# Graph-attention layer: reworked preamble (normalisation split over two engines, target factors computed on TensorE and by biased exponentials) and reworked last output group

A Trainium2 kernel in raw Bass, reviewed for correctness before it was run.

## The reference

~~~python
import numpy as np
import jax
import jax.numpy as jnp
def _softmax(x, axis=-1):
    return jax.nn.softmax(x, axis=axis)
def _gelu(x):
    return jax.nn.gelu(x, approximate=True)
def _silu(x):
    return jax.nn.silu(x)
def _sigmoid(x):
    return jax.nn.sigmoid(x)
def _layernorm(x, axis=-1, eps=1e-05):
    m = jnp.mean(x, axis=axis, keepdims=True)
    v = jnp.var(x, axis=axis, keepdims=True)
    return (x - m) / jnp.sqrt(v + eps)
def _scatter_add(tgt, idx, src, axis=0):
    return tgt.at[idx].add(src)
def _segment_sum(src, seg, n):
    return jax.ops.segment_sum(src, seg, n)
kernel_name = 'mk_adj_preln_d1_adj_r2_539ac5'
def setup_inputs(seed: int=0):
    np.random.seed(seed)
    _w = jnp.asarray
    def _rec_inputs():
        import jax
        import jax.numpy as jnp
        _gk = jax.random.key(seed)
        x = -0.0002928 + 1 * jax.random.normal(jax.random.fold_in(_gk, 1), (4096, 256), jnp.float32)
        _a = jax.random.bernoulli(jax.random.fold_in(_gk, 2), 0.00390625, (4096, 4096))
        adj = _a.astype(jnp.int32)
        return (x, adj)
    x, adj = _rec_inputs()
    def _L0_gnn_setup():
        import jax, jax.numpy as jnp
        import numpy as np
        N = 4096
        IN_F = 256
        OUT_F = 256
        ALPHA = 0.2
        NEG_INF = -9000000000000000.0
        key = jax.random.key(seed)
        k1, k2, k3, k4, k5 = jax.random.split(key, 5)
        x = jax.random.normal(k1, (N, IN_F), dtype=jnp.float32)
        adj = jax.random.randint(k2, (N, N), 0, 2, dtype=jnp.int32)
        W = jax.random.normal(k3, (OUT_F, IN_F), dtype=jnp.float32) / np.sqrt(IN_F)
        a1 = jax.random.normal(k4, (OUT_F,), dtype=jnp.float32) / np.sqrt(2 * OUT_F)
        a2 = jax.random.normal(k5, (OUT_F,), dtype=jnp.float32) / np.sqrt(2 * OUT_F)
        return {'x': x, 'adj': adj, 'W': W, 'a1': a1, 'a2': a2}
    _L0_gnn_all = _L0_gnn_setup()
    _L0_gnn_in = {k: v for k, v in _L0_gnn_all.items() if k in ('W', 'a1', 'a2')}
    del _L0_gnn_all
    return {'x': x, 'adj': adj, 'L0_gnn_W': _L0_gnn_in['W'], 'L0_gnn_a1': _L0_gnn_in['a1'], 'L0_gnn_a2': _L0_gnn_in['a2']}
def reference(x, adj, L0_gnn_W, L0_gnn_a1, L0_gnn_a2):
    import jax
    import jax.numpy as jnp
    def _L0_gnn_ref(x, adj, W, a1, a2):
        import jax, jax.numpy as jnp
        import numpy as np
        N = 4096
        IN_F = 256
        OUT_F = 256
        ALPHA = 0.2
        NEG_INF = -9000000000000000.0
        h = x @ W.T
        src = h @ a1
        dst = h @ a2
        e = jax.nn.leaky_relu(src[:, None] + dst[None, :], negative_slope=ALPHA)
        e = jnp.where(adj == 0, jnp.float32(NEG_INF), e)
        attention = jax.nn.softmax(e, axis=1)
        h_prime = attention @ h
        return h_prime
    h = jnp.maximum(_layernorm(x, axis=-1), 0.0)
    x = x + _L0_gnn_ref(h, adj, L0_gnn_W, L0_gnn_a1, L0_gnn_a2)
    return x
_drawn_inputs = setup_inputs
def setup_inputs(seed=0):
    import zlib
    import numpy as np
    out = dict(_drawn_inputs(seed))
    spreads = {}
    factors = {'L0_gnn_a1': 4.192}
    for name, (base, spread) in spreads.items():
        noise = np.random.default_rng([zlib.crc32(name.encode()), seed]).standard_normal(out[name].shape)
        drawn = base * np.exp(spread * noise) if base else spread * noise
        out[name] = jnp.asarray(drawn.astype(out[name].dtype))
    for name, factor in factors.items():
        out[name] = (out[name] * factor).astype(out[name].dtype)
    return out
~~~

## The kernel before

This version passed the check below.

~~~python
import concourse.bass as bass
from concourse import mybir
from contextlib import ExitStack
def gat_layer(nc, x, adj_t, w, w_t, a1, a2, out):
    fp32, fp16, u32 = mybir.dt.float32, mybir.dt.float16, mybir.dt.uint32
    ALU, ACT, AX = mybir.AluOpType, mybir.ActivationFunctionType, mybir.AxisListType
    P = 128
    N, F = x.shape
    T = N // P
    KC = F // P
    FW = F + 2
    FD = F + 1
    EPS = 1e-5
    RB = 8
    NG = T // RB
    WG = RB * P
    HALF = RB // 2
    U = 8
    Q = T // U
    R = 4
    AHEAD = 2
    XB = 4
    CW = 512
    CB = CW // P
    HN_UP = 2.0 ** 11
    W_UP = 2.0 ** 15
    P_UP = 2.0 ** 15
    V_DOWN = 2.0 ** -15
    B_UP = 2.0 ** 14
    DEN_OVER_NUM = B_UP * V_DOWN / (HN_UP * W_UP * V_DOWN * V_DOWN)
    ctx = ExitStack()
    with ctx:
        def sb(name, shape, dt=fp32):
            return ctx.enter_context(nc.sbuf_tensor(name, shape, dt))
        def sem(name):
            return ctx.enter_context(nc.semaphore(name))
        x_sb = sb("x_sb", [P, T, F])
        h_sb = sb("h_sb", [P, T, FW])
        v_sb = sb("v_sb", [P, T, 2, F + 2], fp16)
        c_row = sb("c_row", [P, N])
        adj_sb = sb("adj_sb", [P, R, WG], u32)
        p_sb = sb("p_sb", [P, R, WG])
        p_hi = sb("p_hi", [P, R, WG], fp16)
        p_lo = sb("p_lo", [P, R, WG], fp16)
        rows_sb = sb("rows_sb", [P, RB, FD])
        ident = sb("ident", [P, P])
        ones = sb("ones", [P, P])
        w_nat = sb("w_nat", [P, KC, F])
        w_f = sb("w_f", [P, KC, FW])
        w_hi = sb("w_hi", [P, KC, FW], fp16)
        w_lo = sb("w_lo", [P, KC, FW], fp16)
        a_sb = sb("a_sb", [P, KC, 2])
        squares = sb("squares", [P, KC, F])
        sumsq = sb("sumsq", [P, 2])
        norms = sb("norms", [P, 2])
        inv_norms = sb("inv_norms", [P, 2])
        w_scale = sb("w_scale", [P, 2])
        sd_scale = sb("sd_scale", [P, 1])
        den_scale = sb("den_scale", [P, 1])
        stats = sb("stats", [P, T, nc.vector.BN_STATS_DIM])
        moments = sb("moments", [P, T, 2])
        eps_sb = sb("eps_sb", [P, 1])
        std = sb("std", [P, T])
        rstd = sb("rstd", [P, T])
        hn_sb = sb("hn_sb", [P, R, F])
        hnt_hi = sb("hnt_hi", [P, R, F], fp16)
        hnt_lo = sb("hnt_lo", [P, R, F], fp16)
        d_part = sb("d_part", [P, 1])
        d_one = sb("d_one", [1, 1])
        d_max = sb("d_max", [P, 1])
        t_col = sb("t_col", [P, T])
        dd_col = sb("dd_col", [P, T])
        c_col = sb("c_col", [P, T])
        g_col = sb("g_col", [P, T])
        b_col = sb("b_col", [P, T])
        bq_col = sb("bq_col", [P, T])
        diag = sb("diag", [P, CB, P])
        den = sb("den", [P, T])
        inv_den = sb("inv_den", [P, T])
        c_turned = sb("c_turned", [T, P])
        c_flat = nc.dram_tensor("c_flat", [T, P], fp32, kind="Internal").ap()
        ps = ctx.enter_context(nc.psum_tensor("ps", [P, 8, 512], fp32))
        bank_w, bank_d, bank_c = 0, 1, 2
        bank_t, bank_h = 4, 6
        x_loaded = [sem(f"x_loaded{m}") for m in range(T // XB)]
        w_loaded = sem("w_loaded")
        adj_loaded = [sem(f"adj_loaded{u}") for u in range(R)]
        consts_ready = sem("consts_ready")
        dve_step = sem("dve_step")
        wa_done = sem("wa_done")
        sumsq_ready = sem("sumsq_ready")
        sumsq_summed = sem("sumsq_summed")
        norms_ready = sem("norms_ready")
        w_split = sem("w_split")
        stats_ready = sem("stats_ready")
        moments_ready = sem("moments_ready")
        rstd_ready = sem("rstd_ready")
        std_ready = sem("std_ready")
        hn_ready = sem("hn_ready")
        hn_turned = sem("hn_turned")
        hnt_hi_ready = sem("hnt_hi_ready")
        hnt_lo_ready = sem("hnt_lo_ready")
        h_done = sem("h_done")
        h_kept = sem("h_kept")
        d_part_ready = sem("d_part_ready")
        d_turned = sem("d_turned")
        d_one_ready = sem("d_one_ready")
        d_spread = sem("d_spread")
        t_ready = sem("t_ready")
        factors_ready = sem("factors_ready")
        b_ready = sem("b_ready")
        diag_ready = sem("diag_ready")
        c_spread = sem("c_spread")
        c_kept = sem("c_kept")
        v_hi_ready = sem("v_hi_ready")
        v_lo_ready = sem("v_lo_ready")
        weights_ready = sem("weights_ready")
        p_hi_ready = sem("p_hi_ready")
        p_lo_ready = sem("p_lo_ready")
        slot_free = sem("slot_free")
        rows_done = sem("rows_done")
        rows_kept = sem("rows_kept")
        den_ready = sem("den_ready")
        inv_den_ready = sem("inv_den_ready")
        out_ready = sem("out_ready")
        rows_free = sem("rows_free")
        c_all_turned = sem("c_all_turned")
        c_turned_kept = sem("c_turned_kept")
        c_flat_stored = sem("c_flat_stored")
        c_row_loaded = sem("c_row_loaded")
        out_stored = [sem(f"out_stored{k}") for k in range(RB)]
        x_v = x.rearrange("(t p) f -> p t f", p=P)
        w_v = w.rearrange("(c p) k -> p c k", p=P)
        w_tv = w_t.rearrange("(c p) o -> p c o", p=P)
        out_v = out.rearrange("(t p) f -> p t f", p=P)
        edges = adj_t.bitcast(u32)
        block = ctx.enter_context(nc.Block())
        @block.sync
        def _(sp):
            sp.dma_start(x_sb[:, 0:XB, :], x_v[:, 0:XB, :]).then_inc(x_loaded[0], 16)
            sp.dma_start(w_nat[:], w_v).then_inc(w_loaded, 16)
            sp.dma_start(w_f[:, :, 0:F], w_tv).then_inc(w_loaded, 16)
            for n, a in enumerate((a1, a2)):
                sp.dma_start(a_sb[:, :, n], a.rearrange("(c p) -> p c", p=P),
                             allow_slow_non_contiguous=True).then_inc(w_loaded, 16)
            for m in range(1, T // XB):
                sp.dma_start(x_sb[:, m * XB:(m + 1) * XB, :], x_v[:, m * XB:(m + 1) * XB, :])\
                  .then_inc(x_loaded[m], 16)
            def load_edges(u, t, g):
                sp.dma_start(adj_sb[:, u % R, :], edges[bass.ds(t * P, P), bass.ds(g * WG, WG)])\
                  .then_inc(adj_loaded[u % R], 16)
            def load_tiles(g, q, first):
                for u in range(U):
                    if u >= R or not first:
                        sp.wait_ge(weights_ready, g * T + q * U + (u - R + 1))
                    load_edges(u, q * U + u, g)
            load_tiles(0, 0, True)
            sp.wait_ge(c_turned_kept, 1)
            sp.dma_start(c_flat, c_turned[:]).then_inc(c_flat_stored, 16)
            sp.wait_ge(c_flat_stored, 16)
            sp.dma_start(c_row[:, WG:N], c_flat.rearrange("t p -> (t p)")[WG:N].partition_broadcast(P))\
              .then_inc(c_row_loaded, 16)
            with sp.Fori(1, Q) as q:
                load_tiles(0, q, False)
            with sp.Fori(1, NG) as g:
                with sp.Fori(0, Q) as q:
                    load_tiles(g, q, False)
        @block.gpsimd
        def _(pool):
            nc.gpsimd.memset(ones[:], 1.0).then_inc(consts_ready, 1)
            nc.gpsimd.memset(eps_sb[:], EPS / HN_UP ** 2).then_inc(consts_ready, 1)
            pool.wait_ge(consts_ready, 2)
            nc.gpsimd.affine_select(out=ident[:], in_=ones[:], compare_op=ALU.is_equal, fill=0.0,
                                    base=0, pattern=[[-1, P]], channel_multiplier=1).then_inc(consts_ready, 1)
            pool.sem_inc(rows_free, RB)
            for t in range(T):
                if t % XB == 0:
                    pool.wait_ge(rstd_ready, t // XB + 1)
                if t >= R:
                    pool.wait_ge(hn_turned, t - R + 1)
                nc.gpsimd.tensor_scalar(hn_sb[:, t % R, :], x_sb[:, t, :], moments[:, t, 0:1], rstd[:, t:t + 1],
                                        ALU.subtract, ALU.mult).then_inc(hn_ready, 1)
            with pool.Fori(0, NG) as g:
                for k in range(RB):
                    pool.wait_ge(out_ready, g * RB + (k + 1))
                    pool.dma_start(out_v[:, bass.ds(g * RB + k, 1), :], rows_sb[:, k:k + 1, 0:F])\
                        .then_inc(out_stored[k], 16)
                for k in range(RB):
                    pool.wait_ge(out_stored[k], g * 16 + 16)
                    pool.sem_inc(rows_free, 1)
        @block.scalar
        def _(act):
            act.wait_ge(sumsq_summed, 1)
            nc.scalar.activation(norms[:], ps[:, bank_w, 8:10], ACT.Sqrt).then_inc(norms_ready, 1)
            def std_of(m):
                act.wait_ge(moments_ready, (m + 1) * XB)
                nc.scalar.activation(std[:, m * XB:(m + 1) * XB], moments[:, m * XB:(m + 1) * XB, 1], ACT.Sqrt,
                                     bias=eps_sb[:, 0:1], scale=HN_UP ** -2).then_inc(std_ready, 1)
            def keep_h(t):
                act.wait_ge(h_done, t + 1)
                nc.scalar.activation(h_sb[:, t, :], ps[:, bank_h + t % 2, 0:FW], ACT.Copy).then_inc(h_kept, 1)
            act.wait_ge(consts_ready, 2)
            std_of(0)
            std_of(1)
            for t in range(T):
                act.wait_ge(hn_turned, t + 1)
                if t >= R:
                    act.wait_ge(h_done, t - R + 1)
                nc.scalar.activation(hnt_hi[:, t % R, :], ps[:, bank_t + t % 2, 0:F], ACT.Relu).then_inc(hnt_hi_ready, 1)
                if t >= 1:
                    keep_h(t - 1)
                if t % XB == XB - 1 and t // XB + 2 < T // XB:
                    std_of(t // XB + 2)
            keep_h(T - 1)
            act.wait_ge(t_ready, 1)
            nc.scalar.activation(c_col[:], t_col[:], ACT.Exp, scale=-0.8).then_inc(factors_ready, 1)
            act.wait_ge(t_ready, 2)
            nc.scalar.activation(g_col[:], dd_col[:], ACT.Exp, scale=0.8).then_inc(factors_ready, 1)
            nc.scalar.activation(b_col[:], dd_col[:], ACT.Exp, scale=0.2).then_inc(factors_ready, 1)
            for m in range(WG // CW):
                act.wait_ge(c_spread, m + 1)
                nc.scalar.activation(c_row[:, m * CW:(m + 1) * CW], ps[:, bank_c + m, :], ACT.Copy).then_inc(c_kept, 1)
            act.wait_ge(c_all_turned, 1)
            nc.scalar.activation(c_turned[:], ps[0:T, bank_w, 0:P], ACT.Copy).then_inc(c_turned_kept, 1)
            def split_hi(u, n):
                act.wait_ge(weights_ready, n + (u + 1))
                act.wait_ge(slot_free, n + (u + 1))
                nc.scalar.activation(p_hi[:, u % R, :], p_sb[:, u % R, :], ACT.Copy, scale=P_UP)\
                    .then_inc(p_hi_ready, 1)
            def keep_rows(g):
                for k in range(RB):
                    act.wait_ge(rows_free, g * RB + (k + 1))
                    act.wait_ge(rows_done, g * RB + (k + 1))
                    nc.scalar.activation(rows_sb[:, k, :], ps[:, k, 0:FD], ACT.Copy).then_inc(rows_kept, 1)
            act.wait_ge(b_ready, 1)
            with act.Fori(0, Q) as q:
                for u in range(U):
                    t = q * U + u
                    nc.scalar.activation(v_sb[:, bass.ds(t, 1), 0, 0:F], h_sb[:, bass.ds(t, 1), 0:F], ACT.Copy,
                                         scale=bq_col[:, bass.ds(t, 1)]).then_inc(v_hi_ready, 1)
                    split_hi(u, q * U)
            with act.Fori(1, NG) as g:
                for u in range(U):
                    if u == AHEAD:
                        keep_rows(g - 1)
                    split_hi(u, g * T)
                with act.Fori(1, Q) as q:
                    for u in range(U):
                        split_hi(u, g * T + q * U)
            keep_rows(NG - 1)
        @block.vector
        def _(dve):
            steps = [0]
            def link(instruction):
                steps[0] += 1
                instruction.then_inc(dve_step, 1)
                dve.wait_ge(dve_step, steps[0])
            def moments_of(t):
                if t % XB == 0:
                    dve.wait_ge(x_loaded[t // XB], 16)
                nc.vector.bn_stats(stats[:, t, :], x_sb[:, t, :]).then_inc(stats_ready, 1)
            def gather(t):
                dve.wait_ge(stats_ready, t + 1)
                nc.vector.bn_aggr(moments[:, t, :], stats[:, t, :]).then_inc(moments_ready, 1)
            def rstd_of(m):
                dve.wait_ge(std_ready, m + 1)
                nc.vector.reciprocal(rstd[:, m * XB:(m + 1) * XB], std[:, m * XB:(m + 1) * XB]).then_inc(rstd_ready, 1)
            def split_hn_lo(t):
                dve.wait_ge(hnt_hi_ready, t + 1)
                nc.vector.scalar_tensor_tensor(out=hnt_lo[:, t % R, :], in0=ps[:, bank_t + t % 2, 0:F], scalar=0.0,
                                               in1=hnt_hi[:, t % R, :], op0=ALU.max, op1=ALU.subtract)\
                    .then_inc(hnt_lo_ready, 1)
            for t in range(2 * XB):
                moments_of(t)
                if t >= 1:
                    gather(t - 1)
            gather(2 * XB - 1)
            dve.wait_ge(w_loaded, 64)
            dve.wait_ge(wa_done, 1)
            nc.vector.tensor_tensor_reduce(out=squares[:], in0=w_f[:, :, 0:F], in1=w_f[:, :, 0:F], scale=1.0, scalar=0.0,
                                           op0=ALU.mult, op1=ALU.add, accum_out=sumsq[:, 0:1])
            link(nc.vector.tensor_copy(w_f[:, :, F:FW], ps[:, bank_w, 0:2 * KC].rearrange("p (c n) -> p c n", c=KC)))
            nc.vector.tensor_tensor_reduce(out=squares[:, :, 0:2], in0=w_f[:, :, F:FW], in1=w_f[:, :, F:FW], scale=1.0,
                                           scalar=0.0, op0=ALU.mult, op1=ALU.add,
                                           accum_out=sumsq[:, 1:2]).then_inc(sumsq_ready, 1)
            dve.wait_ge(norms_ready, 1)
            link(nc.vector.tensor_scalar(norms[:], norms[:], 1e-15, None, ALU.max))
            link(nc.vector.reciprocal(inv_norms[:], norms[:]))
            link(nc.vector.tensor_scalar(w_scale[:], inv_norms[:], W_UP, None, ALU.mult))
            nc.vector.tensor_scalar(sd_scale[:], norms[:, 1:2], 1.0 / (HN_UP * W_UP), None, ALU.mult)
            link(nc.vector.tensor_scalar(den_scale[:], inv_norms[:, 0:1], 1.0 / 8.0, None, ALU.mult))
            for n, (a, b) in enumerate(((0, F), (F, FW))):
                link(nc.vector.tensor_scalar(w_hi[:, :, a:b], w_f[:, :, a:b], w_scale[:, n:n + 1], None, ALU.mult))
                last = nc.vector.scalar_tensor_tensor(out=w_lo[:, :, a:b], in0=w_f[:, :, a:b], scalar=w_scale[:, n:n + 1],
                                                      in1=w_hi[:, :, a:b], op0=ALU.mult, op1=ALU.subtract)
            last.then_inc(w_split, 1)
            rstd_of(0)
            for t in range(T):
                if t + 2 * XB < T:
                    moments_of(t + 2 * XB)
                if t >= 1:
                    split_hn_lo(t - 1)
                if t + 2 * XB < T:
                    gather(t + 2 * XB)
                if t % XB == XB - 1 and t + 1 < T:
                    rstd_of(t // XB + 1)
            split_hn_lo(T - 1)
            dve.wait_ge(h_kept, T)
            link(nc.vector.tensor_reduce(d_part[:], h_sb[:, :, F + 1], AX.X, ALU.max))
            nc.vector.tensor_scalar(d_part[:], d_part[:], sd_scale[:, 0:1], None, ALU.mult).then_inc(d_part_ready, 1)
            dve.wait_ge(d_turned, 1)
            nc.vector.tensor_reduce(d_one[:], ps[0:1, bank_d, 0:P], AX.X, ALU.max).then_inc(d_one_ready, 1)
            nc.vector.tensor_scalar(t_col[:], h_sb[:, :, F], sd_scale[:, 0:1], None, ALU.mult)
            nc.vector.tensor_scalar(dd_col[:], h_sb[:, :, F + 1], sd_scale[:, 0:1], None, ALU.mult)
            dve.wait_ge(d_spread, 1)
            link(nc.vector.tensor_copy(d_max[:], ps[:, bank_d, P:P + 1]))
            nc.vector.tensor_scalar(t_col[:], t_col[:], d_max[:, 0:1], 0.0, ALU.add, ALU.max).then_inc(t_ready, 1)
            nc.vector.tensor_scalar(dd_col[:], dd_col[:], d_max[:, 0:1], None, ALU.subtract).then_inc(t_ready, 1)
            def diagonals(tiles):
                nc.vector.tensor_tensor(diag[:], ident[:, :].unsqueeze(1).to_broadcast([P, CB, P]),
                                        c_col[:, tiles].unsqueeze(2).to_broadcast([P, CB, P]), ALU.mult)\
                    .then_inc(diag_ready, 1)
            dve.wait_ge(factors_ready, 1)
            dve.wait_ge(consts_ready, 3)
            diagonals(slice(0, CB))
            dve.wait_ge(c_spread, 1)
            diagonals(slice(CB, 2 * CB))
            dve.wait_ge(factors_ready, 3)
            nc.vector.tensor_scalar(bq_col[:], b_col[:], V_DOWN, None, ALU.mult).then_inc(b_ready, 1)
            link(nc.vector.tensor_scalar(v_sb[:, :, 0, F], b_col[:], B_UP, None, ALU.mult))
            link(nc.vector.scalar_tensor_tensor(out=v_sb[:, :, 1, F], in0=b_col[:], scalar=B_UP, in1=v_sb[:, :, 0, F],
                                                op0=ALU.mult, op1=ALU.subtract))
            def edge_weights(u, t, loads, g):
                dve.wait_ge(adj_loaded[u % R], loads)
                nc.vector.scalar_tensor_tensor(out=p_sb[:, u % R, :], in0=c_row[:, bass.ds(g * WG, WG)],
                                               scalar=g_col[:, bass.ds(t, 1)], in1=adj_sb[:, u % R, :],
                                               op0=ALU.max, op1=ALU.min).then_inc(weights_ready, 1)
            def split_lo(u, n):
                dve.wait_ge(p_hi_ready, n + (u + 1))
                nc.vector.scalar_tensor_tensor(out=p_lo[:, u % R, :], in0=p_sb[:, u % R, :], scalar=P_UP,
                                               in1=p_hi[:, u % R, :], op0=ALU.mult, op1=ALU.subtract)\
                    .then_inc(p_lo_ready, 1)
            def values_lo(t):
                dve.wait_ge(v_hi_ready, t + 1)
                nc.vector.scalar_tensor_tensor(out=v_sb[:, bass.ds(t, 1), 1, 0:F], in0=h_sb[:, bass.ds(t, 1), 0:F],
                                               scalar=bq_col[:, bass.ds(t, 1)], in1=v_sb[:, bass.ds(t, 1), 0, 0:F],
                                               op0=ALU.mult, op1=ALU.subtract).then_inc(v_lo_ready, 1)
            def inverses(g, half):
                a = half * HALF
                dve.wait_ge(rows_kept, g * RB + (a + HALF))
                nc.vector.tensor_scalar(den[:, bass.ds(g * RB + a, HALF)], rows_sb[:, a:a + HALF, F], den_scale[:, 0:1],
                                        None, ALU.mult).then_inc(den_ready, 1)
                dve.wait_ge(den_ready, g * 2 + (half + 1))
                nc.vector.reciprocal(inv_den[:, bass.ds(g * RB + a, HALF)], den[:, bass.ds(g * RB + a, HALF)])\
                    .then_inc(inv_den_ready, 1)
                dve.wait_ge(inv_den_ready, g * 2 + (half + 1))
            def rows_out(g, k):
                b = g * RB + k
                nc.vector.scalar_tensor_tensor(out=rows_sb[:, k:k + 1, 0:F], in0=rows_sb[:, k:k + 1, 0:F],
                                               scalar=inv_den[:, bass.ds(b, 1)], in1=x_sb[:, bass.ds(b, 1), :],
                                               op0=ALU.mult, op1=ALU.add).then_inc(out_ready, 1)
            def tiles_group0(q, first):
                for u in range(U):
                    edge_weights(u, q * U + u, q * 32 + 16 * (u // R + 1), 0)
                    values_lo(q * U + u)
                    if u > 0 or not first:
                        split_lo(u - 1, q * U)
            def tiles(g, q, first):
                for u in range(U):
                    edge_weights(u, q * U + u, g * (32 * Q) + q * 32 + 16 * (u // R + 1), g)
                    if u > 0 or not first:
                        split_lo(u - 1, g * T + q * U)
                    if first and AHEAD < u <= AHEAD + RB // 2:
                        if (u - AHEAD - 1) % 2 == 0:
                            inverses(g - 1, (u - AHEAD - 1) // 2)
                        for k in range(2 * (u - AHEAD - 1), 2 * (u - AHEAD)):
                            rows_out(g - 1, k)
            dve.wait_ge(c_kept, WG // CW)
            tiles_group0(0, True)
            with dve.Fori(1, Q) as q:
                tiles_group0(q, False)
            split_lo(U - 1, T - U)
            dve.wait_ge(c_row_loaded, 16)
            with dve.Fori(1, NG) as g:
                tiles(g, 0, True)
                with dve.Fori(1, Q) as q:
                    tiles(g, q, False)
                split_lo(U - 1, g * T + (T - U))
            for half in range(2):
                inverses(NG - 1, half)
                for k in range(half * HALF, (half + 1) * HALF):
                    rows_out(NG - 1, k)
        @block.tensor
        def _(pe):
            pe.sem_inc(slot_free, R)
            pe.wait_ge(w_loaded, 64)
            for c in range(KC):
                for o in range(KC):
                    last = nc.tensor.matmul(ps[:, bank_w, 2 * c:2 * c + 2], w_nat[:, o, c * P:(c + 1) * P], a_sb[:, o, :],
                                            start=(o == 0), stop=(o == KC - 1))
            last.then_inc(wa_done, 1)
            pe.wait_ge(consts_ready, 1)
            pe.wait_ge(sumsq_ready, 1)
            nc.tensor.matmul(ps[:, bank_w, 8:10], ones[:], sumsq[:], start=True, stop=True).then_inc(sumsq_summed, 1)
            def turn(t):
                pe.wait_ge(hn_ready, t + 1)
                if t >= 2:
                    pe.wait_ge(hnt_lo_ready, t - 1)
                for c in range(KC):
                    last = nc.tensor.transpose(ps[:, bank_t + t % 2, c * P:(c + 1) * P],
                                               hn_sb[:, t % R, c * P:(c + 1) * P], ident[:])
                last.then_inc(hn_turned, 1)
            def project(t):
                pe.wait_ge(hnt_hi_ready, t + 1)
                if t >= 2:
                    pe.wait_ge(h_kept, t - 1)
                o = ps[:, bank_h + t % 2, 0:FW]
                for c in range(KC):
                    a = hnt_hi[:, t % R, c * P:(c + 1) * P]
                    nc.tensor.matmul(o, a, w_hi[:, c, :], start=(c == 0), stop=False)
                    nc.tensor.matmul(o, a, w_lo[:, c, :], start=False, stop=False)
                pe.wait_ge(hnt_lo_ready, t + 1)
                for c in range(KC):
                    last = nc.tensor.matmul(o, hnt_lo[:, t % R, c * P:(c + 1) * P], w_hi[:, c, :],
                                            start=False, stop=(c == KC - 1))
                last.then_inc(h_done, 1)
            pe.wait_ge(consts_ready, 3)
            pe.wait_ge(w_split, 1)
            turn(0)
            for t in range(T):
                if t + 1 < T:
                    turn(t + 1)
                project(t)
            pe.wait_ge(d_part_ready, 1)
            nc.tensor.transpose(ps[0:1, bank_d, 0:P], d_part[:], ident[:]).then_inc(d_turned, 1)
            pe.wait_ge(d_one_ready, 1)
            nc.tensor.matmul(ps[:, bank_d, P:P + 1], ones[0:1, :], d_one[:], start=True, stop=True).then_inc(d_spread, 1)
            def spread_c(bank, chunks):
                pe.wait_ge(diag_ready, chunks)
                nc.tensor.matmul(ps[:, bank, :], ones[:], diag[:], start=True, stop=True).then_inc(c_spread, 1)
            for m in range(WG // CW):
                spread_c(bank_c + m, m + 1)
            nc.tensor.transpose(ps[0:T, bank_w, 0:P], c_col[:], ident[:]).then_inc(c_all_turned, 1)
            def sums(u, t, n, g, first, last):
                hi, lo = p_hi[:, u % R, :], p_lo[:, u % R, :]
                def product(k, part, v, start, stop):
                    return nc.tensor.matmul(ps[:, k, 0:FD], part[:, k * P:(k + 1) * P], v_sb[:, bass.ds(t, 1), v, 0:FD],
                                            start=start, stop=stop, skip_group_check=True)
                pe.wait_ge(p_hi_ready, n + (u + 1))
                if last:
                    pe.wait_ge(p_lo_ready, n + (u + 1))
                    for k in range(RB):
                        product(k, hi, 0, False, False)
                        product(k, hi, 1, False, False)
                        product(k, lo, 0, False, True).then_inc(rows_done, 1)
                    pe.wait_ge(rows_done, (g + 1) * RB)
                    pe.sem_inc(slot_free, 1)
                    return
                for k in range(RB):
                    if first and g is not None:
                        pe.wait_ge(rows_kept, (g - 1) * RB + (k + 1))
                    product(k, hi, 0, first, False)
                    product(k, hi, 1, False, False)
                pe.wait_ge(p_lo_ready, n + (u + 1))
                for k in range(RB):
                    done = product(k, lo, 0, False, False)
                done.then_inc(slot_free, 1)
            def tiles(g, q, first, last):
                for u in range(U):
                    if g is None:
                        pe.wait_ge(v_lo_ready, q * U + (u + 1))
                    n = q * U if g is None else g * T + q * U
                    sums(u, q * U + u, n, 0 if g is None and last else g, first and u == 0, last and u == U - 1)
            def group(g):
                tiles(g, 0, True, False)
                with pe.Fori(1, Q - 1) as q:
                    tiles(g, q, False, False)
                tiles(g, Q - 1, False, True)
            pe.wait_ge(c_turned_kept, 1)
            group(None)
            with pe.Fori(1, NG) as g:
                group(g)
def kernel(x, adj, L0_gnn_W, L0_gnn_a1, L0_gnn_a2):
    import numpy as np
    import concourse.bacc as bacc
    from concourse.bass_utils import run_bass_kernel_spmd as run
    w = np.asarray(L0_gnn_W)
    arrays = {
        "x": np.ascontiguousarray(x),
        "adj_t": np.ascontiguousarray(np.asarray(adj).T),
        "w": np.ascontiguousarray(w),
        "w_t": np.ascontiguousarray(w.T),
        "a1": np.ascontiguousarray(L0_gnn_a1),
        "a2": np.ascontiguousarray(L0_gnn_a2),
    }
    nc = bacc.Bacc("TRN2", target_bir_lowering=False, num_devices=1)
    args = [nc.dram_tensor(name, a.shape, mybir.dt.from_np(a.dtype), kind="ExternalInput").ap()
            for name, a in arrays.items()]
    out = nc.dram_tensor("out", arrays["x"].shape, mybir.dt.float32, kind="ExternalOutput").ap()
    gat_layer(nc, *args, out)
    return run(nc, [arrays], core_ids=[0]).results[0]["out"]
~~~

## The change

The change shortens the serial stretches before and after the main edge loop. Normalisation moves from GpSimd to VectorE (even tiles) and ScalarE (odd tiles). The target logits of the first 1024 nodes are spread over all partitions by fp16 matmuls against a column-replicated weight, so the diagonal products disappear, and scale and shift are folded into the Exp activations. At the end, each group's last two source tiles are finished bank by bank, and VectorE normalises the last group straight out of PSUM while SP stores it.

~~~diff
--- before.py
+++ after.py
@@ -19,10 +19,10 @@
     Q = T // U
     R = 4
     AHEAD = 2
     XB = 4
-    CW = 512
-    CB = CW // P
+    CT = 512 // P
+    CW = CT * P
     HN_UP = 2.0 ** 11
     W_UP = 2.0 ** 15
     P_UP = 2.0 ** 15
     V_DOWN = 2.0 ** -15
@@ -54,34 +54,34 @@
         sumsq = sb("sumsq", [P, 2])
         norms = sb("norms", [P, 2])
         inv_norms = sb("inv_norms", [P, 2])
         w_scale = sb("w_scale", [P, 2])
-        sd_scale = sb("sd_scale", [P, 1])
+        w1_hi = sb("w1_hi", [P, KC, P], fp16)
+        w1_lo = sb("w1_lo", [P, KC, P], fp16)
+        exp_scale = sb("exp_scale", [P, 3])
+        exp_bias = sb("exp_bias", [P, 2])
         den_scale = sb("den_scale", [P, 1])
         stats = sb("stats", [P, T, nc.vector.BN_STATS_DIM])
         moments = sb("moments", [P, T, 2])
         eps_sb = sb("eps_sb", [P, 1])
         std = sb("std", [P, T])
         rstd = sb("rstd", [P, T])
+        shift = sb("shift", [P, T])
         hn_sb = sb("hn_sb", [P, R, F])
         hnt_hi = sb("hnt_hi", [P, R, F], fp16)
         hnt_lo = sb("hnt_lo", [P, R, F], fp16)
         d_part = sb("d_part", [P, 1])
         d_one = sb("d_one", [1, 1])
-        d_max = sb("d_max", [P, 1])
-        t_col = sb("t_col", [P, T])
-        dd_col = sb("dd_col", [P, T])
         c_col = sb("c_col", [P, T])
         g_col = sb("g_col", [P, T])
         b_col = sb("b_col", [P, T])
         bq_col = sb("bq_col", [P, T])
-        diag = sb("diag", [P, CB, P])
         den = sb("den", [P, T])
         inv_den = sb("inv_den", [P, T])
         c_turned = sb("c_turned", [T, P])
         c_flat = nc.dram_tensor("c_flat", [T, P], fp32, kind="Internal").ap()
         ps = ctx.enter_context(nc.psum_tensor("ps", [P, 8, 512], fp32))
-        bank_w, bank_d, bank_c = 0, 1, 2
+        bank_w, bank_d, bank_s = 0, 1, 2
         bank_t, bank_h = 4, 6
         x_loaded = [sem(f"x_loaded{m}") for m in range(T // XB)]
         w_loaded = sem("w_loaded")
         adj_loaded = [sem(f"adj_loaded{u}") for u in range(R)]
@@ -95,9 +95,11 @@
         stats_ready = sem("stats_ready")
         moments_ready = sem("moments_ready")
         rstd_ready = sem("rstd_ready")
         std_ready = sem("std_ready")
-        hn_ready = sem("hn_ready")
+        shift_ready = sem("shift_ready")
+        hn_even_ready = sem("hn_even_ready")
+        hn_odd_ready = sem("hn_odd_ready")
         hn_turned = sem("hn_turned")
         hnt_hi_ready = sem("hnt_hi_ready")
         hnt_lo_ready = sem("hnt_lo_ready")
         h_done = sem("h_done")
@@ -105,14 +107,16 @@
         d_part_ready = sem("d_part_ready")
         d_turned = sem("d_turned")
         d_one_ready = sem("d_one_ready")
         d_spread = sem("d_spread")
-        t_ready = sem("t_ready")
-        factors_ready = sem("factors_ready")
+        exp_bias_ready = sem("exp_bias_ready")
+        g_ready = sem("g_ready")
+        c_exp_ready = sem("c_exp_ready")
+        c_col_exp_ready = sem("c_col_exp_ready")
+        b_exp_ready = sem("b_exp_ready")
+        c_col_ready = sem("c_col_ready")
+        s_spread = sem("s_spread")
         b_ready = sem("b_ready")
-        diag_ready = sem("diag_ready")
-        c_spread = sem("c_spread")
-        c_kept = sem("c_kept")
         v_hi_ready = sem("v_hi_ready")
         v_lo_ready = sem("v_lo_ready")
         weights_ready = sem("weights_ready")
         p_hi_ready = sem("p_hi_ready")
@@ -122,8 +126,9 @@
         rows_kept = sem("rows_kept")
         den_ready = sem("den_ready")
         inv_den_ready = sem("inv_den_ready")
         out_ready = sem("out_ready")
+        last_stored = sem("last_stored")
         rows_free = sem("rows_free")
         c_all_turned = sem("c_all_turned")
         c_turned_kept = sem("c_turned_kept")
         c_flat_stored = sem("c_flat_stored")
@@ -164,24 +169,21 @@
                 load_tiles(0, q, False)
             with sp.Fori(1, NG) as g:
                 with sp.Fori(0, Q) as q:
                     load_tiles(g, q, False)
+            for k in range(RB):
+                sp.wait_ge(out_ready, (NG - 1) * RB + k + 1)
+                sp.dma_start(out_v[:, (NG - 1) * RB + k, :], rows_sb[:, k, 0:F]).then_inc(last_stored, 16)
+            sp.wait_ge(last_stored, 16 * RB)
         @block.gpsimd
         def _(pool):
             nc.gpsimd.memset(ones[:], 1.0).then_inc(consts_ready, 1)
             nc.gpsimd.memset(eps_sb[:], EPS / HN_UP ** 2).then_inc(consts_ready, 1)
             pool.wait_ge(consts_ready, 2)
             nc.gpsimd.affine_select(out=ident[:], in_=ones[:], compare_op=ALU.is_equal, fill=0.0,
                                     base=0, pattern=[[-1, P]], channel_multiplier=1).then_inc(consts_ready, 1)
             pool.sem_inc(rows_free, RB)
-            for t in range(T):
-                if t % XB == 0:
-                    pool.wait_ge(rstd_ready, t // XB + 1)
-                if t >= R:
-                    pool.wait_ge(hn_turned, t - R + 1)
-                nc.gpsimd.tensor_scalar(hn_sb[:, t % R, :], x_sb[:, t, :], moments[:, t, 0:1], rstd[:, t:t + 1],
-                                        ALU.subtract, ALU.mult).then_inc(hn_ready, 1)
-            with pool.Fori(0, NG) as g:
+            with pool.Fori(0, NG - 1) as g:
                 for k in range(RB):
                     pool.wait_ge(out_ready, g * RB + (k + 1))
                     pool.dma_start(out_v[:, bass.ds(g * RB + k, 1), :], rows_sb[:, k:k + 1, 0:F])\
                         .then_inc(out_stored[k], 16)
@@ -189,38 +191,51 @@
                     pool.wait_ge(out_stored[k], g * 16 + 16)
                     pool.sem_inc(rows_free, 1)
         @block.scalar
         def _(act):
-            act.wait_ge(sumsq_summed, 1)
-            nc.scalar.activation(norms[:], ps[:, bank_w, 8:10], ACT.Sqrt).then_inc(norms_ready, 1)
             def std_of(m):
                 act.wait_ge(moments_ready, (m + 1) * XB)
                 nc.scalar.activation(std[:, m * XB:(m + 1) * XB], moments[:, m * XB:(m + 1) * XB, 1], ACT.Sqrt,
                                      bias=eps_sb[:, 0:1], scale=HN_UP ** -2).then_inc(std_ready, 1)
             def keep_h(t):
                 act.wait_ge(h_done, t + 1)
                 nc.scalar.activation(h_sb[:, t, :], ps[:, bank_h + t % 2, 0:FW], ACT.Copy).then_inc(h_kept, 1)
+            def normalise_odd(t):
+                act.wait_ge(shift_ready, t // XB + 1)
+                if t >= R:
+                    act.wait_ge(hn_turned, t - R + 1)
+                nc.scalar.activation(hn_sb[:, t % R, :], x_sb[:, t, :], ACT.Identity, bias=shift[:, t:t + 1],
+                                     scale=rstd[:, t:t + 1]).then_inc(hn_odd_ready, 1)
             act.wait_ge(consts_ready, 2)
             std_of(0)
+            act.wait_ge(sumsq_summed, 1)
+            nc.scalar.activation(norms[:], ps[:, bank_w, 8:10], ACT.Sqrt).then_inc(norms_ready, 1)
+            normalise_odd(1)
             std_of(1)
             for t in range(T):
                 act.wait_ge(hn_turned, t + 1)
                 if t >= R:
                     act.wait_ge(h_done, t - R + 1)
                 nc.scalar.activation(hnt_hi[:, t % R, :], ps[:, bank_t + t % 2, 0:F], ACT.Relu).then_inc(hnt_hi_ready, 1)
+                if t % 2 == 0 and t + 3 < T:
+                    normalise_odd(t + 3)
                 if t >= 1:
                     keep_h(t - 1)
                 if t % XB == XB - 1 and t // XB + 2 < T // XB:
                     std_of(t // XB + 2)
             keep_h(T - 1)
-            act.wait_ge(t_ready, 1)
-            nc.scalar.activation(c_col[:], t_col[:], ACT.Exp, scale=-0.8).then_inc(factors_ready, 1)
-            act.wait_ge(t_ready, 2)
-            nc.scalar.activation(g_col[:], dd_col[:], ACT.Exp, scale=0.8).then_inc(factors_ready, 1)
-            nc.scalar.activation(b_col[:], dd_col[:], ACT.Exp, scale=0.2).then_inc(factors_ready, 1)
+            act.wait_ge(exp_bias_ready, 1)
             for m in range(WG // CW):
-                act.wait_ge(c_spread, m + 1)
-                nc.scalar.activation(c_row[:, m * CW:(m + 1) * CW], ps[:, bank_c + m, :], ACT.Copy).then_inc(c_kept, 1)
+                act.wait_ge(s_spread, (m + 1) * CT)
+                nc.scalar.activation(c_row[:, m * CW:(m + 1) * CW], ps[:, bank_s + m, :], ACT.Exp,
+                                     bias=exp_bias[:, 0:1], scale=exp_scale[:, 0:1]).then_inc(c_exp_ready, 1)
+                if m == 0:
+                    nc.scalar.activation(g_col[:], h_sb[:, :, F + 1], ACT.Exp, bias=exp_bias[:, 0:1],
+                                         scale=exp_scale[:, 1:2]).then_inc(g_ready, 1)
+            nc.scalar.activation(b_col[:], h_sb[:, :, F + 1], ACT.Exp, bias=exp_bias[:, 1:2],
+                                 scale=exp_scale[:, 2:3]).then_inc(b_exp_ready, 1)
+            nc.scalar.activation(c_col[:], h_sb[:, :, F], ACT.Exp, bias=exp_bias[:, 0:1],
+                                 scale=exp_scale[:, 0:1]).then_inc(c_col_exp_ready, 1)
             act.wait_ge(c_all_turned, 1)
             nc.scalar.activation(c_turned[:], ps[0:T, bank_w, 0:P], ACT.Copy).then_inc(c_turned_kept, 1)
             def split_hi(u, n):
                 act.wait_ge(weights_ready, n + (u + 1))
@@ -246,36 +261,46 @@
                     split_hi(u, g * T)
                 with act.Fori(1, Q) as q:
                     for u in range(U):
                         split_hi(u, g * T + q * U)
-            keep_rows(NG - 1)
         @block.vector
         def _(dve):
             steps = [0]
             def link(instruction):
                 steps[0] += 1
                 instruction.then_inc(dve_step, 1)
                 dve.wait_ge(dve_step, steps[0])
-            def moments_of(t):
+            def stats_of(t):
                 if t % XB == 0:
                     dve.wait_ge(x_loaded[t // XB], 16)
                 nc.vector.bn_stats(stats[:, t, :], x_sb[:, t, :]).then_inc(stats_ready, 1)
             def gather(t):
                 dve.wait_ge(stats_ready, t + 1)
                 nc.vector.bn_aggr(moments[:, t, :], stats[:, t, :]).then_inc(moments_ready, 1)
             def rstd_of(m):
                 dve.wait_ge(std_ready, m + 1)
-                nc.vector.reciprocal(rstd[:, m * XB:(m + 1) * XB], std[:, m * XB:(m + 1) * XB]).then_inc(rstd_ready, 1)
+                batch = slice(m * XB, (m + 1) * XB)
+                nc.vector.reciprocal(rstd[:, batch], std[:, batch]).then_inc(rstd_ready, 1)
+                dve.wait_ge(rstd_ready, m + 1)
+                nc.vector.scalar_tensor_tensor(out=shift[:, batch], in0=moments[:, batch, 0], scalar=-1.0,
+                                               in1=rstd[:, batch], op0=ALU.mult, op1=ALU.mult).then_inc(shift_ready, 1)
             def split_hn_lo(t):
                 dve.wait_ge(hnt_hi_ready, t + 1)
                 nc.vector.scalar_tensor_tensor(out=hnt_lo[:, t % R, :], in0=ps[:, bank_t + t % 2, 0:F], scalar=0.0,
                                                in1=hnt_hi[:, t % R, :], op0=ALU.max, op1=ALU.subtract)\
                     .then_inc(hnt_lo_ready, 1)
-            for t in range(2 * XB):
-                moments_of(t)
-                if t >= 1:
-                    gather(t - 1)
-            gather(2 * XB - 1)
+            def normalise_even(t):
+                if t >= R:
+                    dve.wait_ge(hn_turned, t - R + 1)
+                nc.vector.tensor_scalar(hn_sb[:, t % R, :], x_sb[:, t, :], moments[:, t, 0:1], rstd[:, t:t + 1],
+                                        ALU.subtract, ALU.mult).then_inc(hn_even_ready, 1)
+            def moments_of_batch(m):
+                for t in range(m * XB, (m + 1) * XB):
+                    stats_of(t)
+                    if t > m * XB:
+                        gather(t - 1)
+                gather(t)
+            moments_of_batch(0)
             dve.wait_ge(w_loaded, 64)
             dve.wait_ge(wa_done, 1)
             nc.vector.tensor_tensor_reduce(out=squares[:], in0=w_f[:, :, 0:F], in1=w_f[:, :, 0:F], scale=1.0, scalar=0.0,
                                            op0=ALU.mult, op1=ALU.add, accum_out=sumsq[:, 0:1])
@@ -286,51 +311,54 @@
             dve.wait_ge(norms_ready, 1)
             link(nc.vector.tensor_scalar(norms[:], norms[:], 1e-15, None, ALU.max))
             link(nc.vector.reciprocal(inv_norms[:], norms[:]))
             link(nc.vector.tensor_scalar(w_scale[:], inv_norms[:], W_UP, None, ALU.mult))
-            nc.vector.tensor_scalar(sd_scale[:], norms[:, 1:2], 1.0 / (HN_UP * W_UP), None, ALU.mult)
+            for n, factor in enumerate((-0.8, 0.8, 0.2)):
+                nc.vector.tensor_scalar(exp_scale[:, n:n + 1], norms[:, 1:2], factor / (HN_UP * W_UP), None, ALU.mult)
             link(nc.vector.tensor_scalar(den_scale[:], inv_norms[:, 0:1], 1.0 / 8.0, None, ALU.mult))
             for n, (a, b) in enumerate(((0, F), (F, FW))):
                 link(nc.vector.tensor_scalar(w_hi[:, :, a:b], w_f[:, :, a:b], w_scale[:, n:n + 1], None, ALU.mult))
                 last = nc.vector.scalar_tensor_tensor(out=w_lo[:, :, a:b], in0=w_f[:, :, a:b], scalar=w_scale[:, n:n + 1],
                                                       in1=w_hi[:, :, a:b], op0=ALU.mult, op1=ALU.subtract)
-            last.then_inc(w_split, 1)
+            link(last)
+            nc.vector.tensor_copy(w1_hi[:], w_hi[:, :, F:F + 1].to_broadcast([P, KC, P]))
+            nc.vector.tensor_copy(w1_lo[:], w_lo[:, :, F:F + 1].to_broadcast([P, KC, P])).then_inc(w_split, 1)
+            moments_of_batch(1)
             rstd_of(0)
+            normalise_even(0)
+            normalise_even(2)
             for t in range(T):
+                if t % XB == 0 and t + XB < T:
+                    rstd_of(t // XB + 1)
+                if t % 2 == 1 and t + 3 < T:
+                    normalise_even(t + 3)
                 if t + 2 * XB < T:
-                    moments_of(t + 2 * XB)
+                    stats_of(t + 2 * XB)
                 if t >= 1:
                     split_hn_lo(t - 1)
                 if t + 2 * XB < T:
                     gather(t + 2 * XB)
-                if t % XB == XB - 1 and t + 1 < T:
-                    rstd_of(t // XB + 1)
             split_hn_lo(T - 1)
             dve.wait_ge(h_kept, T)
-            link(nc.vector.tensor_reduce(d_part[:], h_sb[:, :, F + 1], AX.X, ALU.max))
-            nc.vector.tensor_scalar(d_part[:], d_part[:], sd_scale[:, 0:1], None, ALU.mult).then_inc(d_part_ready, 1)
+            nc.vector.tensor_reduce(d_part[:], h_sb[:, :, F + 1], AX.X, ALU.max).then_inc(d_part_ready, 1)
             dve.wait_ge(d_turned, 1)
             nc.vector.tensor_reduce(d_one[:], ps[0:1, bank_d, 0:P], AX.X, ALU.max).then_inc(d_one_ready, 1)
-            nc.vector.tensor_scalar(t_col[:], h_sb[:, :, F], sd_scale[:, 0:1], None, ALU.mult)
-            nc.vector.tensor_scalar(dd_col[:], h_sb[:, :, F + 1], sd_scale[:, 0:1], None, ALU.mult)
             dve.wait_ge(d_spread, 1)
-            link(nc.vector.tensor_copy(d_max[:], ps[:, bank_d, P:P + 1]))
-            nc.vector.tensor_scalar(t_col[:], t_col[:], d_max[:, 0:1], 0.0, ALU.add, ALU.max).then_inc(t_ready, 1)
-            nc.vector.tensor_scalar(dd_col[:], dd_col[:], d_max[:, 0:1], None, ALU.subtract).then_inc(t_ready, 1)
-            def diagonals(tiles):
-                nc.vector.tensor_tensor(diag[:], ident[:, :].unsqueeze(1).to_broadcast([P, CB, P]),
-                                        c_col[:, tiles].unsqueeze(2).to_broadcast([P, CB, P]), ALU.mult)\
-                    .then_inc(diag_ready, 1)
-            dve.wait_ge(factors_ready, 1)
-            dve.wait_ge(consts_ready, 3)
-            diagonals(slice(0, CB))
-            dve.wait_ge(c_spread, 1)
-            diagonals(slice(CB, 2 * CB))
-            dve.wait_ge(factors_ready, 3)
+            nc.vector.tensor_scalar(exp_bias[:, 1:2], exp_scale[:, 2:3], ps[:, bank_d, P:P + 1], -1.0, ALU.mult, ALU.mult)
+            nc.vector.tensor_scalar(exp_bias[:, 0:1], exp_scale[:, 0:1], ps[:, bank_d, P:P + 1], None, ALU.mult)\
+                .then_inc(exp_bias_ready, 1)
+            for m in range(WG // CW):
+                dve.wait_ge(c_exp_ready, m + 1)
+                first = c_row[:, m * CW:(m + 1) * CW]
+                link(nc.vector.tensor_scalar(first, first, 1.0, None, ALU.min))
+            dve.wait_ge(b_exp_ready, 1)
             nc.vector.tensor_scalar(bq_col[:], b_col[:], V_DOWN, None, ALU.mult).then_inc(b_ready, 1)
             link(nc.vector.tensor_scalar(v_sb[:, :, 0, F], b_col[:], B_UP, None, ALU.mult))
             link(nc.vector.scalar_tensor_tensor(out=v_sb[:, :, 1, F], in0=b_col[:], scalar=B_UP, in1=v_sb[:, :, 0, F],
                                                 op0=ALU.mult, op1=ALU.subtract))
+            dve.wait_ge(c_col_exp_ready, 1)
+            nc.vector.tensor_scalar(c_col[:], c_col[:], 1.0, None, ALU.min).then_inc(c_col_ready, 1)
+            dve.wait_ge(g_ready, 1)
             def edge_weights(u, t, loads, g):
                 dve.wait_ge(adj_loaded[u % R], loads)
                 nc.vector.scalar_tensor_tensor(out=p_sb[:, u % R, :], in0=c_row[:, bass.ds(g * WG, WG)],
                                                scalar=g_col[:, bass.ds(t, 1)], in1=adj_sb[:, u % R, :],
@@ -374,9 +402,8 @@
                         if (u - AHEAD - 1) % 2 == 0:
                             inverses(g - 1, (u - AHEAD - 1) // 2)
                         for k in range(2 * (u - AHEAD - 1), 2 * (u - AHEAD)):
                             rows_out(g - 1, k)
-            dve.wait_ge(c_kept, WG // CW)
             tiles_group0(0, True)
             with dve.Fori(1, Q) as q:
                 tiles_group0(q, False)
             split_lo(U - 1, T - U)
@@ -385,12 +412,17 @@
                 tiles(g, 0, True)
                 with dve.Fori(1, Q) as q:
                     tiles(g, q, False)
                 split_lo(U - 1, g * T + (T - U))
-            for half in range(2):
-                inverses(NG - 1, half)
-                for k in range(half * HALF, (half + 1) * HALF):
-                    rows_out(NG - 1, k)
+            for k in range(RB):
+                b = (NG - 1) * RB + k
+                dve.wait_ge(rows_done, b + 1)
+                link(nc.vector.tensor_scalar(den[:, b:b + 1], ps[:, k, F:FD], den_scale[:, 0:1], None, ALU.mult))
+                link(nc.vector.reciprocal(inv_den[:, b:b + 1], den[:, b:b + 1]))
+                if k == 0:
+                    dve.wait_ge(rows_free, (NG - 1) * RB + RB)
+                nc.vector.scalar_tensor_tensor(out=rows_sb[:, k, 0:F], in0=ps[:, k, 0:F], scalar=inv_den[:, b:b + 1],
+                                               in1=x_sb[:, b, :], op0=ALU.mult, op1=ALU.add).then_inc(out_ready, 1)
         @block.tensor
         def _(pe):
             pe.sem_inc(slot_free, R)
             pe.wait_ge(w_loaded, 64)
@@ -402,9 +434,9 @@
             pe.wait_ge(consts_ready, 1)
             pe.wait_ge(sumsq_ready, 1)
             nc.tensor.matmul(ps[:, bank_w, 8:10], ones[:], sumsq[:], start=True, stop=True).then_inc(sumsq_summed, 1)
             def turn(t):
-                pe.wait_ge(hn_ready, t + 1)
+                pe.wait_ge(hn_odd_ready if t % 2 else hn_even_ready, t // 2 + 1)
                 if t >= 2:
                     pe.wait_ge(hnt_lo_ready, t - 1)
                 for c in range(KC):
                     last = nc.tensor.transpose(ps[:, bank_t + t % 2, c * P:(c + 1) * P],
@@ -423,55 +455,65 @@
                 for c in range(KC):
                     last = nc.tensor.matmul(o, hnt_lo[:, t % R, c * P:(c + 1) * P], w_hi[:, c, :],
                                             start=False, stop=(c == KC - 1))
                 last.then_inc(h_done, 1)
+            def spread_s(t):
+                o = ps[:, bank_s + t // CT, (t % CT) * P:(t % CT + 1) * P]
+                for c in range(KC):
+                    hi, lo = (part[:, t % R, c * P:(c + 1) * P] for part in (hnt_hi, hnt_lo))
+                    nc.tensor.matmul(o, w1_hi[:, c, :], hi, start=(c == 0), stop=False)
+                    nc.tensor.matmul(o, w1_lo[:, c, :], hi, start=False, stop=False)
+                    last = nc.tensor.matmul(o, w1_hi[:, c, :], lo, start=False, stop=(c == KC - 1))
+                last.then_inc(s_spread, 1)
             pe.wait_ge(consts_ready, 3)
+            turn(0)
             pe.wait_ge(w_split, 1)
-            turn(0)
             for t in range(T):
                 if t + 1 < T:
                     turn(t + 1)
                 project(t)
+                if t < RB:
+                    spread_s(t)
             pe.wait_ge(d_part_ready, 1)
             nc.tensor.transpose(ps[0:1, bank_d, 0:P], d_part[:], ident[:]).then_inc(d_turned, 1)
             pe.wait_ge(d_one_ready, 1)
             nc.tensor.matmul(ps[:, bank_d, P:P + 1], ones[0:1, :], d_one[:], start=True, stop=True).then_inc(d_spread, 1)
-            def spread_c(bank, chunks):
-                pe.wait_ge(diag_ready, chunks)
-                nc.tensor.matmul(ps[:, bank, :], ones[:], diag[:], start=True, stop=True).then_inc(c_spread, 1)
-            for m in range(WG // CW):
-                spread_c(bank_c + m, m + 1)
+            pe.wait_ge(c_col_ready, 1)
             nc.tensor.transpose(ps[0:T, bank_w, 0:P], c_col[:], ident[:]).then_inc(c_all_turned, 1)
-            def sums(u, t, n, g, first, last):
-                hi, lo = p_hi[:, u % R, :], p_lo[:, u % R, :]
-                def product(k, part, v, start, stop):
-                    return nc.tensor.matmul(ps[:, k, 0:FD], part[:, k * P:(k + 1) * P], v_sb[:, bass.ds(t, 1), v, 0:FD],
-                                            start=start, stop=stop, skip_group_check=True)
+            def product(u, t, k, part, v, start, stop):
+                return nc.tensor.matmul(ps[:, k, 0:FD], part[:, u % R, k * P:(k + 1) * P], v_sb[:, bass.ds(t, 1), v, 0:FD],
+                                        start=start, stop=stop, skip_group_check=True)
+            def sums(u, t, n, g, first):
                 pe.wait_ge(p_hi_ready, n + (u + 1))
-                if last:
-                    pe.wait_ge(p_lo_ready, n + (u + 1))
-                    for k in range(RB):
-                        product(k, hi, 0, False, False)
-                        product(k, hi, 1, False, False)
-                        product(k, lo, 0, False, True).then_inc(rows_done, 1)
-                    pe.wait_ge(rows_done, (g + 1) * RB)
-                    pe.sem_inc(slot_free, 1)
-                    return
                 for k in range(RB):
                     if first and g is not None:
                         pe.wait_ge(rows_kept, (g - 1) * RB + (k + 1))
-                    product(k, hi, 0, first, False)
-                    product(k, hi, 1, False, False)
+                    product(u, t, k, p_hi, 0, first, False)
+                    product(u, t, k, p_hi, 1, False, False)
                 pe.wait_ge(p_lo_ready, n + (u + 1))
                 for k in range(RB):
-                    done = product(k, lo, 0, False, False)
+                    done = product(u, t, k, p_lo, 0, False, False)
                 done.then_inc(slot_free, 1)
+            def last_sums(t, n, g):
+                pe.wait_ge(p_lo_ready, n + U)
+                for k in range(RB):
+                    for u in (U - 2, U - 1):
+                        product(u, t + u, k, p_hi, 0, False, False)
+                        product(u, t + u, k, p_hi, 1, False, False)
+                        done = product(u, t + u, k, p_lo, 0, False, u == U - 1)
+                    done.then_inc(rows_done, 1)
+                pe.wait_ge(rows_done, (g + 1) * RB)
+                pe.sem_inc(slot_free, 2)
             def tiles(g, q, first, last):
-                for u in range(U):
+                n = q * U if g is None else g * T + q * U
+                for u in range(U - 2 if last else U):
                     if g is None:
                         pe.wait_ge(v_lo_ready, q * U + (u + 1))
-                    n = q * U if g is None else g * T + q * U
-                    sums(u, q * U + u, n, 0 if g is None and last else g, first and u == 0, last and u == U - 1)
+                    sums(u, q * U + u, n, g, first and u == 0)
+                if last:
+                    if g is None:
+                        pe.wait_ge(v_lo_ready, T)
+                    last_sums(q * U, n, 0 if g is None else g)
             def group(g):
                 tiles(g, 0, True, False)
                 with pe.Fori(1, Q - 1) as q:
                     tiles(g, q, False, False)
~~~

## The check

The check is the build for the chip, then a run in the instruction-level simulator with its race detector on. The run must end, and the outputs must be finite and agree with the reference within bounds. The ways it can end:

A. it passes
B. a data race: two accesses to the same memory (SBUF, PSUM or DRAM) that nothing orders, a PSUM bank conflict among them
C. a semaphore race: a wait that different increments can meet, or an increment or clear that is not ordered with a wait and can change what the wait sees
D. deadlock or hang: instructions wait on each other for ever, whether the build finds the cycle, the simulator stops, or the run times out
E. NaN or inf turns up in an output or on the way
F. wrong values: finite, but they differ from the reference by more than the check allows
G. a read of memory that was never written or still holds another tile's data, or an access out of bounds
H. the build refuses the kernel: no space, an operand or instruction that the hardware rules do not allow, or a check of the builder such as low-precision accumulation
I. the chip stops the program with an error

## The review, before the run

**Most exposed: `hnt_hi`/`hnt_lo` reuse.** `spread_s(t)` is a new reader, placed after `project(t)`, and increments only `s_spread`. The overwrite of the slot still waits on `act.wait_ge(h_done, t - R + 1)`, which does not cover it. However, ScalarE first waits `hn_turned, t + 1`. `turn(t)` follows `spread_s(t - 4)` in TensorE program order, and TensorE completes in order, as the skill page on TensorE says. VectorE's `hnt_lo` write waits on `hnt_hi_ready`, so it inherits the order. Closed.

**Normalisation counts.** Evens are 0, 2, then t+3 for odd t up to 27, which gives 0 to 30. Odds are 1, then t+3 for even t up to 28, which gives 1 to 31. `turn` waits `t // 2 + 1` on the matching semaphore, and each semaphore has one producer. `hn_sb` slots wait `hn_turned, t - R + 1`. ScalarE's `rstd` and `shift` reads are covered by `shift_ready`. `moments` is covered through `std_ready`.

**Cycles in the preamble.**
- `rstd_of(k+1)` at VectorE trip 4k needs `std_of(k+1)` at ScalarE trip 4k-1.
- That needs `moments_ready` 4k+8, and `gather(4k+7)` runs at VectorE trip 4k-1.
- `keep_h(4k-2)`, which precedes it, needs `split_hn_lo(4k-2)`, also in VectorE trip 4k-1.
- At the start, `std_of(0)` needs only four moments, and the norm chain completes before `normalise_even(0)`. No cycle.

**Banks 2 and 3.** Eight `spread_s` calls fill 4 x 128 columns per bank. The groups are sequential and closed, so `start` clearing the bank's bits costs nothing. ScalarE waits `s_spread` at 4 and 8. The main loop overwrites the banks only after `c_turned_kept`, which is later in ScalarE order.

**Factors.** The c argument is -0.8(s + dmax), g's is 0.8(d - dmax), and b's is 0.2(d - dmax). The signs of `exp_scale` and `exp_bias` agree. `min(c, 1)` equals the old clamp at zero. With s of order ten at most, exp stays finite. Column F of `w_hi` is the a1 projection, and tile and column order match `c_row`.

**Chain.** ScalarE's exponentials, VectorE's `c_col_ready`, TensorE's `c_all_turned` and ScalarE's `c_turned_kept` run one way. `exp_scale` is settled by the following `link` on `den_scale`.

**Last two source tiles.** Before `last_sums`, `slot_free` is 4 + 30 = 34 in group 0, and `split_hi(7)` needs 32, so it can proceed. The next group's u = 2 needs 35, reached only by `pe.sem_inc(slot_free, 2)` after `pe.wait_ge(rows_done, (g + 1) * RB)`. `p_lo_ready` at n+8 also implies both `p_hi` tiles. Group 0 additionally waits `v_lo_ready, T`.

**Tail.**
- `keep_rows` now covers groups 0 to 2, giving `rows_kept` 24, the largest value anyone waits for.
- Pool gives `rows_free` 8 + 3 x 8 = 32, exactly VectorE's wait before it writes `rows_sb`.
- `rows_done, b + 1` means bank k is closed. TensorE then writes only other banks.
- Denominator and reciprocal are both linked.
- SP waits `out_ready` 25 to 32. `last_stored` is waited only at its total of 128.

**Operands and space.** `scalar_tensor_tensor` takes one PSUM tensor input. Dropping `diag` outweighs the added `w1` tiles. No removed name is still referenced. The broadcast copy into `w1_hi` has matching shapes, and its source is linked.

**Least trust:** `ps[:, bank_d, P:P + 1]` used directly as a VectorE pointer scalar, where the old code copied it to SBUF first. A builder check on that operand would refuse the kernel. The skill page on PSUM excludes pointer scalars from the one-PSUM-input limit, and `d_spread` orders the read, so it should be accepted.

Chances: A 85%, B 5%, C 1%, D 2%, E 1%, F 2%, G 1%, H 3%, I 0%.

Forecast: A.

## The result

The version passed the check.

## Why

**Projection slots.** `spread_s(t)` reads `hnt_hi` and `hnt_lo` after `project(t)` has signalled `h_done`, so `act.wait_ge(h_done, t - R + 1)` does not cover it.
- The earlier line `act.wait_ge(hn_turned, t + 1)` does. Slot t % 4 last held tile t-4, read by `spread_s(t - 4)` in TensorE trip t-4. `turn(t)` is issued in trip t-1, so its increment comes after that read.
- VectorE writes `hnt_lo` only after `hnt_hi_ready`, and inherits the order.
- Had `spread_s` been run several trips later, this cover would be gone. Not run.

**Start of ScalarE and VectorE.** VectorE gathers four tiles, then waits `norms_ready`, and only later calls `moments_of_batch(1)`. ScalarE runs `std_of(0)`, which needs four moments, then the norms, then `normalise_odd(1)` and `std_of(1)`. With `std_of(1)` placed before the norms, ScalarE would wait for eight moments while VectorE waited for the norms: a deadlock. Not run.

**Steady preamble.** At trip 4k, for k of 1 or more, `rstd_of(k+1)` waits for `std_of(k+1)`, which ScalarE issues in trip 4k-1. That needs 4k+8 moments, and `gather(4k+7)` is in VectorE trip 4k-1. Even and odd tiles have separate semaphores with one producer each, so `t // 2 + 1` counts exactly.

**Factors.** `exp_bias[:, 0:1]` is -0.8 times the scaled maximum of d, and `exp_bias[:, 1:2]` is -0.2 times it.
- c is therefore exp(-0.8(s + dmax)), g is exp(0.8(d - dmax)) and b is exp(0.2(d - dmax)).
- The old clamp of the argument at zero becomes `ALU.min` with 1.0, applied to `c_row` and to `c_col`. Without the second clamp, nodes 1024 and up could carry c above 1.
- VectorE takes the maximum from PSUM as a pointer scalar. The Trainium skill's page on PSUM leaves pointer scalars out of the one-PSUM-input limit, and the build accepted this one.

**Banks.** The eight spreads fill banks 2 and 3, and ScalarE waits `s_spread` at 4 and 8. The edge loop rewrites banks 0 to 7 only after `c_turned_kept`. That follows VectorE's read of bank 1 through `exp_bias_ready`, and ScalarE's own reads by its program order.

**Last two source tiles.** `last_sums` waits for `p_lo_ready` at n + 8, so both tiles must get their `p_hi` slots first.
- In group 0 `slot_free` stands at 4 + 30 = 34, and `split_hi(7)` asks for 32.
- The next group asks for 33 and 34 for tiles 0 and 1, whose old slots held tiles 28 and 29, released by `sums`. It asks for 35 for tile 2.
- `pe.sem_inc(slot_free, 2)` supplies that after all eight banks are done. With an increment of 1 the next group's tile 3 would have to wait for that group's own tile 0 to be released, and the shortfall would grow by one with each group. Not run.

**Tail.** ScalarE keeps rows for groups 0 to 2. Pool supplies `rows_free` 8 + 24 = 32, the value VectorE waits for before rewriting `rows_sb`. VectorE reads bank k after its own `rows_done`, while TensorE writes only later banks. SP waits `out_ready` 25 to 32 and then the full 128 of `last_stored`.

The pass settles that the build, the race detector and the bounds accept all this together. It does not isolate any wait, and it gives neither the error margin nor the speed. That the Exp for c stays finite rests on the sizes of s and of the maximum of d in these inputs, not on a clamp before the Exp.

## On a chip

The ScalarE page of the Trainium skill says that `Exp` is a table fit with errors up to 165 ULP measured on the chip for inputs in [1,2), and nothing shown says how closely the simulator models that or how much margin the check leaves. From the code, the slots that `spread_s` reads are protected by waits on later TensorE increments, so on the chip they rest on TensorE finishing matmuls in program order, which the skill's TensorE page supports. No run on a chip is shown.

## The review in hindsight

The review forecast A, and it was right. The deciding step was the first one: it saw that `act.wait_ge(h_done, t - R + 1)` no longer covers all readers of the `hnt_hi` slots, and then found the earlier `hn_turned` wait that does. Counting `slot_free` as 34 against 32, and then 35 against the increment of 2, closed the other likely place.

It placed least trust in the PSUM pointer scalar and gave the reason it should be accepted; the build agreed.

One small omission: for bank 1 it showed that `d_spread` orders the read after the write, but not what keeps the edge loop from overwriting the value too early. The chain from `exp_bias_ready` to `c_turned_kept` does that. The start-up order of the norms against `std_of(1)` was also settled in half a sentence, though swapping those two would deadlock.

## What to carry to other kernels

When a change adds a reader to a rotating buffer, check whether the old release signal still fires after the last read; if not, look for a signal that the reading engine raises on a compute instruction after that read and that the writer already waits for, and check that this engine completes in order, which a DMA queue does not; if there is none, add a wait. When two tiles are released together, count the slot semaphore both before the joint step, where its inputs must still get slots, and after it, where the next group must not start early. When a preamble is reordered on several engines, write out each engine's new order and check each wait against what the producer must pass first.
